# CIN kernel: coefficient table built on the TensorEngine straight into its final row layout with a mask, and the prologue and per-batch schedule rearranged

A Trainium2 kernel in raw Bass, reviewed for correctness before it was run.

## The reference

~~~python
import numpy as np
import jax
import jax.numpy as jnp
def _softmax(x, axis=-1):
    return jax.nn.softmax(x, axis=axis)
def _gelu(x):
    return jax.nn.gelu(x, approximate=True)
def _silu(x):
    return jax.nn.silu(x)
def _sigmoid(x):
    return jax.nn.sigmoid(x)
def _layernorm(x, axis=-1, eps=1e-05):
    m = jnp.mean(x, axis=axis, keepdims=True)
    v = jnp.var(x, axis=axis, keepdims=True)
    return (x - m) / jnp.sqrt(v + eps)
def _scatter_add(tgt, idx, src, axis=0):
    return tgt.at[idx].add(src)
def _segment_sum(src, seg, n):
    return jax.ops.segment_sum(src, seg, n)
kernel_name = 'mk_rec_standalone_d1_rec_r8_6adf0b'
def setup_inputs(seed: int=0):
    np.random.seed(seed)
    _w = jnp.asarray
    def _rec_inputs():
        import jax
        import jax.numpy as jnp
        _rk = jax.random.key(seed)
        r_x = -0.000611745 + 1.00059 * jax.random.normal(jax.random.fold_in(_rk, 1), (512, 39, 64), jnp.float32)
        return r_x
    r_x = _rec_inputs()
    def _L0_rec_setup():
        import jax, jax.numpy as jnp
        import numpy as np
        B, M, D = (1024, 39, 64)
        H1, H2 = (128, 128)
        def _cin_forward(x, Ws):
            x0 = x
            h = x
            outs = []
            for W in Ws:
                h = jnp.einsum('bid,bjd,ijh->bhd', x0, h, W)
                outs.append(h)
            out = jnp.concatenate(outs, axis=1)
            return out.sum(axis=-1)
        key = jax.random.key(seed)
        kx, k0, k1 = jax.random.split(key, 3)
        x = jax.random.normal(kx, (B, M, D), dtype=jnp.float32)
        W0 = jax.random.uniform(k0, (M, M, H1), minval=-0.05, maxval=0.05, dtype=jnp.float32)
        W1 = jax.random.uniform(k1, (M, H1, H2), minval=-0.05, maxval=0.05, dtype=jnp.float32)
        return {'x': x, 'W0': W0, 'W1': W1}
    _L0_rec_all = _L0_rec_setup()
    _L0_rec_in = {k: v for k, v in _L0_rec_all.items() if k in ('W0', 'W1')}
    del _L0_rec_all
    return {'r_x': r_x, 'L0_rec_W0': _L0_rec_in['W0'], 'L0_rec_W1': _L0_rec_in['W1']}
def reference(r_x, L0_rec_W0, L0_rec_W1):
    import jax
    import jax.numpy as jnp
    def _L0_rec_ref(x, W0, W1):
        import jax, jax.numpy as jnp
        import numpy as np
        B, M, D = (1024, 39, 64)
        H1, H2 = (128, 128)
        def _cin_forward(x, Ws):
            x0 = x
            h = x
            outs = []
            for W in Ws:
                h = jnp.einsum('bid,bjd,ijh->bhd', x0, h, W)
                outs.append(h)
            out = jnp.concatenate(outs, axis=1)
            return out.sum(axis=-1)
        return _cin_forward(x, (W0, W1))
    y = _L0_rec_ref(r_x, L0_rec_W0, L0_rec_W1)
    return y
_drawn_inputs = setup_inputs
def setup_inputs(seed=0):
    import zlib
    import numpy as np
    out = dict(_drawn_inputs(seed))
    spreads = {}
    factors = {}
    for name, (base, spread) in spreads.items():
        noise = np.random.default_rng([zlib.crc32(name.encode()), seed]).standard_normal(out[name].shape)
        drawn = base * np.exp(spread * noise) if base else spread * noise
        out[name] = jnp.asarray(drawn.astype(out[name].dtype))
    for name, factor in factors.items():
        out[name] = (out[name] * factor).astype(out[name].dtype)
    return out
~~~

## The kernel before

This version passed the check below.

~~~python
from contextlib import ExitStack
import concourse.bass as bass
from concourse import mybir
F32 = mybir.dt.float32
ALU = mybir.AluOpType
ONE = 20
PLACES = 40
H0 = list(range(20))
H1 = list(range(21, 40))
N0 = list(range(8))
P0 = list(range(8, 20))
P1 = list(range(21, 32))
N1 = list(range(32, 40))
ROWS = 32
ROW0 = (8, 0)
LIST = 230
SLOTS = 115
X_MAIN = 9
X_N1 = 58
X_N0 = 68
X_WORDS = 78
X_PLACES = list(range(11, 20)) + list(range(40)) + list(range(21, 30)) + N1 + [32, 33] + N0 + [0, 1]
COPY0, COPY1 = 9, 11
def lists():
    first = [(32 + i, 32 + (i + k) % 8) for k in (0, 2) for i in range(8)] + [(32 + i, 36 + i) for i in range(4)]
    first += [(i, (i - 9 + k) % 20) for i in range(20) for k in range(10)] + [(10 + i, i) for i in range(10)]
    main = [[(21 + i, 21 + (i + k) % 19) for k in range(10)] for i in range(19)]
    second = [(21 + i, ONE) for i in range(COPY0)] + [(i, (i + k) % 8) for k in (0, 2) for i in range(8)]
    second += sum(main[:9], [])
    second += [(29 + i, ONE) for i in range(COPY1)] + [(i, i + 4) for i in range(4)] + sum(main[9:], [])
    assert len(first) == len(second) == LIST
    return first, second
def is_extra(which, pair):
    return pair[0] in (N0 if which else N1)
def v_tables():
    names = [("A0", l) for l in H0] + [("AN", l) for l in H0] + [("AX", l) for l in N1]
    names += [("B0", l) for l in H1] + [("BN", l) for l in H1] + [("BX", l) for l in N0] + [("ZERO", 0)]
    return {name: i for i, name in enumerate(names)}
def terms(which, pair):
    table = v_tables()
    a, b = pair
    if b == ONE:
        return [(table["ZERO", 0], 0)]
    both = [(a, b)] if a == b else [(a, b), (b, a)]
    if is_extra(which, pair):
        return [(table["BX" if which else "AX", l], m) for l, m in both]
    kept = P1 if which else P0
    return [(table["AB"[which] + ("0" if m in kept else "N"), l], m) for l, m in both]
V_ROWS = len(v_tables())
def cin_kernel(nc: bass.Bass, x: bass.AP, u_list: bass.AP, w1: bass.AP, v_first: bass.AP, v_second: bass.AP,
               w0_t2: bass.AP, c1_x: bass.AP, out: bass.AP):
    P, ALL_PAIRS, _ = x.shape
    HID = w1.shape[2]
    HALF = P // 2
    PAIRS = 32
    UNIT = 8
    GROUP = 4
    B = 2 * PAIRS
    BATCHES = ALL_PAIRS // PAIRS
    BATCH_UNITS = PAIRS // UNIT
    UNITS = ALL_PAIRS // UNIT
    GROUPS = ALL_PAIRS // GROUP
    BATCH_GROUPS = PAIRS // GROUP
    BANK = 512
    PROD_RING = 4
    X_RING = 6
    PROD = UNIT * 2 * LIST
    XU = UNIT * X_WORDS
    WORDS = 53120
    DIRECT_BANKS = 8
    IN_BANK = BANK // HID
    MIXED = (SLOTS + IN_BANK - 1) // IN_BANK
    CROSS = COPY1
    ctx = ExitStack()
    with ctx:
        def sem(name):
            return ctx.enter_context(nc.semaphore(name))
        arena = ctx.enter_context(nc.sbuf_tensor("arena", [P, WORDS], F32))
        psum = ctx.enter_context(nc.psum_tensor("psum", [P, 8 * BANK], F32))
        used = [0]
        def take(words):
            at = used[0]
            used[0] += words
            assert used[0] <= WORDS
            return at
        def view(start, *dims, rows=(0, P)):
            return bass.AP(arena, rows[0] * WORDS + start, [[WORDS, rows[1] - rows[0]]] + [[s, n] for s, n in dims])
        def bank_view(start, *dims, rows=(0, P)):
            return bass.AP(psum, rows[0] * 8 * BANK + start,
                           [[8 * BANK, rows[1] - rows[0]]] + [[s, n] for s, n in dims])
        c0 = take(SLOTS * HID)
        s0 = [take(SLOTS * B) for _ in range(2)]
        prod0 = take(PROD_RING * PROD)
        x0 = take(X_RING * XU)
        w0_t2_0 = take(4 * HID)
        c1_x0 = take(CROSS * HID)
        t2_0 = take(2 * 4 * B)
        stage0 = take(2 * HID)
        out_sb0 = take(2 * HID)
        D_WORDS = ROWS * HID
        d0 = [prod0, prod0 + D_WORDS, prod0 + 2 * D_WORDS, s0[0]]
        w0_t2_second0 = prod0 + 3 * D_WORDS
        c1_x_second0 = w0_t2_second0 + 4 * HID
        assert c1_x_second0 + CROSS * HID <= x0
        v0 = t2_0
        assert v0 + V_ROWS * ROWS <= WORDS
        v_second0 = s0[0] + D_WORDS
        assert v_second0 + V_ROWS * ROWS <= s0[1]
        w1_0 = s0[1]
        u0 = w1_0 + PLACES * HID
        u_raw0 = u0 + 2 * LIST
        assert u_raw0 + 4 * LIST <= prod0
        c_zeroed = sem("c_zeroed")
        u_loaded = [sem(f"u_loaded{i}") for i in range(2)]
        u_ready = sem("u_ready")
        w1_loaded = [sem(f"w1_loaded{i}") for i in range(4)]
        v_loaded = sem("v_loaded")
        v_ready = sem("v_ready")
        out1_loaded = sem("out1_loaded")
        out1_ready = sem("out1_ready")
        direct_filled = sem("direct_filled")
        direct_copied = sem("direct_copied")
        c_landed = sem("c_landed")
        mixed_filled = sem("mixed_filled")
        c_added = sem("c_added")
        x_loaded = [sem(f"x_loaded{i}") for i in range(X_RING)]
        prod_ready = sem("prod_ready")
        copies_ready = sem("copies_ready")
        filled = sem("filled")
        emptied = sem("emptied")
        t2_moved = [sem(f"t2_moved{i}") for i in range(2)]
        batch_done = sem("batch_done")
        staged = sem("staged")
        out_ready = sem("out_ready")
        out_stored = sem("out_stored")
        W1_PIECES = [(0, 8), (8, 16), (16, 28), (28, 40)]
        DIRECT = [(g, which, q) for g in range(PLACES // 4) for which in range(2) for q in range(2)
                  if 4 * g >= ROW0[which] and 4 * g + 4 <= ROW0[which] + ROWS]
        def direct_slots(g, which, q):
            extra = g < 2 if which else g >= 8
            if which:
                return (COPY0 if extra else COPY0 + 16) if q == 0 else (COPY1 if extra else COPY1 + 4)
            return 20 if q == 0 and not extra else 0
        ZEROED = COPY0 + 16
        C_LANDED = 16 * 4 * len(DIRECT)
        FIRST_LIST, SECOND_LIST = lists()
        PAIR_OF = [FIRST_LIST[:SLOTS], SECOND_LIST[:SLOTS], FIRST_LIST[SLOTS:], SECOND_LIST[SLOTS:]]
        def mixed_bank(k):
            return k if k < 8 else k % 4
        COUPLES = [4, 6, 0]
        def couple(g):
            return g % 2 if g < BATCH_GROUPS else g % 3
        def last_user(g):
            earlier = [e for e in range(g) if couple(e) == couple(g)]
            return earlier[-1] if earlier else None
        SUMS_BEHIND = {16: 0, 20: 1, 24: 2, 28: 3}
        PRODUCTS_BEHIND = {7: 0, 10: 1, 13: 2, 16: 3}
        block = ctx.enter_context(nc.Block())
        @block.gpsimd
        def _(pool):
            nc.gpsimd.memset(view(c0, (1, ZEROED * HID)), 0.0).then_inc(c_zeroed, 1)
            for u in range(UNITS):
                x, to = x0 + u % X_RING * XU, prod0 + u % PROD_RING * PROD + LIST
                pool.wait_ge(x_loaded[u % X_RING], 16 * (u // X_RING + 1))
                if u < PROD_RING:
                    pool.wait_ge(c_landed, C_LANDED)
                    pool.wait_ge(out1_ready, 2)
                else:
                    pool.wait_ge(filled, 2 * (u - PROD_RING + 1))
                T, TO = (X_WORDS, UNIT), (2 * LIST, UNIT)
                nc.gpsimd.tensor_copy(view(to, TO, (1, COPY0)), view(x + X_MAIN + 21, T, (1, COPY0)))
                nc.gpsimd.tensor_copy(view(to + SLOTS, TO, (1, COPY1)), view(x + X_MAIN + 29, T, (1, COPY1)))\
                    .then_inc(copies_ready, 1)
        @block.sync
        def _(sp):
            def load_x(u):
                sp.dma_start(view(x0 + u % X_RING * XU, (X_WORDS, UNIT), (1, X_WORDS)),
                             x[:, u * UNIT:(u + 1) * UNIT, :]).then_inc(x_loaded[u % X_RING], 16)
            def load_u(which):
                sp.dma_start(view(u_raw0 + 2 * which * LIST, (1, 2 * LIST)), u_list[which]).then_inc(u_loaded[which], 16)
            def load_w1(i):
                f0, f1 = W1_PIECES[i]
                sp.dma_start(view(w1_0 + f0 * HID, (HID, f1 - f0), (1, HID)), w1[:, f0:f1, :])\
                    .then_inc(w1_loaded[i], 16)
            load_u(1)
            load_w1(0)
            load_u(0)
            for i in range(1, len(W1_PIECES)):
                load_w1(i)
            sp.dma_start(view(v0, (1, V_ROWS * ROWS)), v_first).then_inc(v_loaded, 16)
            sp.dma_start(view(v_second0, (1, V_ROWS * ROWS)), v_second).then_inc(v_loaded, 16)
            sp.wait_ge(c_zeroed, 1)
            for i, (g, which, q) in enumerate(DIRECT):
                sp.wait_ge(direct_copied, i + 1)
                j = direct_slots(g, which, q)
                c = 2 * q + which
                row = ROWS * c + 4 * g - ROW0[which]
                for f in range(4):
                    sp.dma_start(view(c0 + j * HID, (HID, SLOTS - j), (1, HID), rows=(row + f, row + f + 1)),
                                 view(d0[c] + (4 * g - ROW0[which] + f) * HID, (1, HID), rows=(j, SLOTS)))\
                        .then_inc(c_landed, 16)
                if i == 8:
                    sp.dma_start(view(w0_t2_0, (1, 4 * HID)), w0_t2[0]).then_inc(out1_loaded, 16)
                    sp.dma_start(view(w0_t2_second0, (1, 4 * HID)), w0_t2[1]).then_inc(out1_loaded, 16)
                    sp.dma_start(view(c1_x0, (1, CROSS * HID)), c1_x[0]).then_inc(out1_loaded, 16)
                    sp.dma_start(view(c1_x_second0, (1, CROSS * HID)), c1_x[1]).then_inc(out1_loaded, 16)
            for u in range(X_RING):
                load_x(u)
            def gather(n):
                sp.wait_ge(emptied, BATCH_GROUPS * (n + 1))
                if n == 0:
                    sp.wait_ge(c_added, MIXED)
                if n >= 2:
                    sp.wait_ge(batch_done, n - 1)
                for c in range(4):
                    row = ROWS * c + ONE - ROW0[c % 2]
                    sp.dma_start(view(t2_0 + (4 * (n % 2) + c) * B, (1, B), rows=(0, SLOTS)),
                                 view(s0[n % 2], (B, SLOTS), (1, B), rows=(row, row + 1))).then_inc(t2_moved[n % 2], 16)
            def store(n):
                sp.wait_ge(out_ready, n + 1)
                sp.dma_start(out[n * B:(n + 1) * B, :], view(out_sb0, (1, 2 * HID), rows=(0, HALF)))\
                    .then_inc(out_stored, 16)
            for u in range(UNITS):
                if u + X_RING < UNITS:
                    sp.wait_ge(filled, 2 * (u + 1))
                    load_x(u + X_RING)
                n, turn = divmod(u, BATCH_UNITS)
                if turn == BATCH_UNITS - 1:
                    gather(n)
                if turn == 1 and n >= 2:
                    store(n - 2)
            for n in range(BATCHES - 2, BATCHES):
                store(n)
            sp.wait_ge(out_stored, 16 * BATCHES)
        @block.vector
        def _(dve):
            add = nc.vector.tensor_tensor
            mult = nc.vector.tensor_tensor
            for which in (1, 0):
                raw = u_raw0 + 2 * which * LIST
                dve.wait_ge(u_loaded[which], 16)
                add(view(u0 + which * LIST, (1, LIST)), view(raw, (1, LIST)), view(raw + LIST, (1, LIST)), ALU.add)\
                    .then_inc(u_ready, 1)
            dve.wait_ge(v_loaded, 32)
            v = view(v0, (1, V_ROWS * ROWS))
            add(v, v, view(v_second0, (1, V_ROWS * ROWS)), ALU.add).then_inc(v_ready, 1)
            dve.wait_ge(out1_loaded, 64)
            for at, second, words in ((w0_t2_0, w0_t2_second0, 4 * HID), (c1_x0, c1_x_second0, CROSS * HID)):
                w = view(at, (1, words))
                add(w, w, view(second, (1, words)), ALU.add).then_inc(out1_ready, 1)
            def products(u):
                x, to = x0 + u % X_RING * XU, prod0 + u % PROD_RING * PROD
                dve.wait_ge(x_loaded[u % X_RING], 16 * (u // X_RING + 1))
                if u >= PROD_RING:
                    dve.wait_ge(filled, 2 * (u - PROD_RING + 1))
                T, TO = (X_WORDS, UNIT), (2 * LIST, UNIT)
                second = to + LIST
                main, half = x + X_MAIN, x + X_MAIN + 21
                mult(view(to + 20, TO, (10, 20), (1, 10)), view(main, T, (1, 20), (0, 10)),
                     view(x, T, (1, 20), (1, 10)), ALU.mult)
                mult(view(to + 220, TO, (1, 10)), view(main + 10, T, (1, 10)), view(main, T, (1, 10)), ALU.mult)
                mult(view(to, TO, (8, 2), (1, 8)), view(x + X_N1, T, (0, 2), (1, 8)), view(x + X_N1, T, (2, 2), (1, 8)),
                     ALU.mult)
                mult(view(second + 9, TO, (8, 2), (1, 8)), view(x + X_N0, T, (0, 2), (1, 8)),
                     view(x + X_N0, T, (2, 2), (1, 8)), ALU.mult)
                mult(view(to + 16, TO, (LIST + 110, 2), (1, 4)), view(x + X_N1, T, (X_N0 - X_N1, 2), (1, 4)),
                     view(x + X_N1 + 4, T, (X_N0 - X_N1, 2), (1, 4)), ALU.mult)
                mult(view(second + 25, TO, (10, 9), (1, 10)), view(half, T, (1, 9), (0, 10)),
                     view(half, T, (1, 9), (1, 10)), ALU.mult)
                mult(view(second + 130, TO, (10, 10), (1, 10)), view(half + 9, T, (1, 10), (0, 10)),
                     view(half + 9, T, (1, 10), (1, 10)), ALU.mult).then_inc(prod_ready, 1)
            def take_out(n):
                dve.wait_ge(staged, n + 1)
                if n >= 1:
                    dve.wait_ge(out_stored, 16 * n)
                add(view(out_sb0, (1, 2 * HID), rows=(0, HALF)),
                    bank_view((2 + n % 2) * BANK, (1, 2 * HID), rows=(0, HALF)),
                    view(stage0, (1, 2 * HID), rows=(0, HALF)), ALU.add).then_inc(out_ready, 1)
            dve.wait_ge(c_landed, C_LANDED)
            for k in range(MIXED):
                words = min(IN_BANK, SLOTS - IN_BANK * k) * HID
                c = view(c0 + k * BANK, (1, words))
                dve.wait_ge(mixed_filled, k + 1)
                add(c, c, bank_view(mixed_bank(k) * BANK, (1, words)), ALU.add).then_inc(c_added, 1)
                if k in PRODUCTS_BEHIND:
                    products(PRODUCTS_BEHIND[k])
            for u in range(BATCH_UNITS, UNITS):
                n, turn = divmod(u, BATCH_UNITS)
                if turn == 2 and n >= 2:
                    take_out(n - 2)
                products(u)
            for n in range(BATCHES - 2, BATCHES):
                take_out(n)
        @block.scalar
        def _(act):
            for i, (g, which, q) in enumerate(DIRECT):
                act.wait_ge(direct_filled, i + 1)
                nc.scalar.copy(view(d0[2 * q + which] + (4 * g - ROW0[which]) * HID, (1, 4 * HID), rows=(0, SLOTS)),
                               bank_view(i % DIRECT_BANKS * BANK, (1, 4 * HID), rows=(0, SLOTS)))\
                    .then_inc(direct_copied, 1)
            def stage(n):
                act.wait_ge(batch_done, n + 1)
                if n >= 1:
                    act.wait_ge(out_ready, n)
                nc.scalar.copy(view(stage0, (1, 2 * HID), rows=(0, HALF)),
                               bank_view((2 + n % 2) * BANK, (1, 2 * HID), rows=(HALF, P))).then_inc(staged, 1)
            act.wait_ge(c_landed, C_LANDED)
            act.wait_ge(v_ready, 1)
            for g in range(GROUPS):
                n, in_batch = divmod(g, BATCH_GROUPS)
                at = COUPLES[couple(g)] * BANK
                act.wait_ge(filled, g + 1)
                nc.scalar.copy(view(s0[n % 2] + 8 * in_batch, (1, 2), (B, SLOTS), (2, GROUP)),
                               bank_view(at, (BANK, 2), (GROUP, SLOTS), (1, GROUP))).then_inc(emptied, 1)
                if in_batch == 2 and n >= 2:
                    stage(n - 2)
            for n in range(BATCHES - 2, BATCHES):
                stage(n)
        @block.tensor
        def _(pe):
            for i, (g, which, q) in enumerate(DIRECT):
                for piece, (f0, _) in enumerate(W1_PIECES):
                    if 4 * g == f0 and (i == 0 or DIRECT[i - 1][0] != g):
                        pe.wait_ge(w1_loaded[piece], 16)
                if i == 0:
                    pe.wait_ge(u_ready, 1)
                if which == 0:
                    pe.wait_ge(u_ready, 2)
                if i >= DIRECT_BANKS:
                    pe.wait_ge(direct_copied, i - DIRECT_BANKS + 1)
                nc.tensor.matmul(bank_view(i % DIRECT_BANKS * BANK, (1, 4 * HID), rows=(0, SLOTS)),
                                 view(u0 + which * LIST + q * SLOTS, (1, SLOTS)),
                                 view(w1_0 + 4 * g * HID, (1, 4 * HID)), start=True, stop=True).then_inc(direct_filled, 1)
            def mixed(k):
                bank = mixed_bank(k)
                if k < 8:
                    pe.wait_ge(direct_copied, len(DIRECT) - DIRECT_BANKS + k + 1)
                else:
                    pe.wait_ge(c_added, k - 8 + 1 if k < 12 else k - 4 + 1)
                first = [True] * 4
                for j in range(IN_BANK * k, min(IN_BANK * k + IN_BANK, SLOTS)):
                    of = [terms(c % 2, PAIR_OF[c][j]) for c in range(4)]
                    for t in range(2):
                        for c in range(4):
                            if t >= len(of[c]):
                                continue
                            row, m = of[c][t]
                            done = nc.tensor.matmul(
                                bank_view(bank * BANK + j % IN_BANK * HID, (1, HID), rows=(ROWS * c, ROWS * c + ROWS)),
                                view(v0 + row * ROWS, (1, ROWS)), view(w1_0 + m * HID, (1, HID)),
                                start=first[c], stop=True, skip_group_check=True)
                            first[c] = False
                done.then_inc(mixed_filled, 1)
            def sums(g):
                u, turn = divmod(g, 2)
                before = last_user(g)
                if before is not None:
                    pe.wait_ge(emptied, before + 1)
                else:
                    pe.wait_ge(c_added, COUPLES[couple(g)] + 2 if g < BATCH_GROUPS else MIXED)
                if turn == 0:
                    pe.wait_ge(prod_ready, u + 1)
                    pe.wait_ge(copies_ready, u + 1)
                for m in range(GROUP):
                    pair = GROUP * turn + m
                    for r in range(2):
                        rows = (HALF * r, HALF * r + HALF)
                        for c in range(4):
                            which, q = c % 2, c // 2
                            done = nc.tensor.matmul(
                                bank_view((COUPLES[couple(g)] + r) * BANK + m, (GROUP, SLOTS),
                                          rows=(ROWS * c, ROWS * c + ROWS)),
                                view(x0 + u % X_RING * XU + pair * X_WORDS + X_MAIN + ROW0[which], (1, ROWS), rows=rows),
                                view(prod0 + u % PROD_RING * PROD + pair * 2 * LIST + which * LIST + q * SLOTS, (1, SLOTS),
                                     rows=rows), start=True, stop=True)
                done.then_inc(filled, 1)
            def weigh(n, turn):
                at = (2 + n % 2) * BANK
                if turn == 0:
                    pe.wait_ge(emptied, BATCH_GROUPS * (n + 1))
                    if n == 0:
                        pe.wait_ge(c_added, MIXED)
                    if n >= 2:
                        pe.wait_ge(out_ready, n - 1)
                each = -(-SLOTS // BATCH_UNITS)
                for j in range(each * turn, min(each * turn + each, SLOTS)):
                    side = j % 2
                    rows = (HALF * side, HALF * side + HALF)
                    sums_of = view(s0[n % 2] + j * B, (1, B))
                    nc.tensor.matmul(bank_view(at + HID, (1, HID), rows=rows), sums_of, view(c0 + j * HID, (1, HID)),
                                     start=j < 2, stop=True, skip_group_check=True)
                if turn < BATCH_UNITS - 1:
                    return
                if n == 0:
                    pe.wait_ge(out1_ready, 2)
                for j in range(CROSS):
                    side = j % 2
                    nc.tensor.matmul(bank_view(at, (1, HID), rows=(HALF * side, HALF * side + HALF)),
                                     view(s0[n % 2] + j * B, (1, B)), view(c1_x0 + j * HID, (1, HID)),
                                     start=False, stop=True, skip_group_check=True)
                pe.wait_ge(t2_moved[n % 2], 64 * (n // 2 + 1))
                for c in range(4):
                    side = 1 - c % 2
                    done = nc.tensor.matmul(bank_view(at, (1, HID), rows=(HALF * side, HALF * side + HALF)),
                                            view(t2_0 + (4 * (n % 2) + c) * B, (1, B), rows=(0, SLOTS)),
                                            view(w0_t2_0 + c * HID, (1, HID), rows=(0, SLOTS)),
                                            start=False, stop=True, skip_group_check=True)
                done.then_inc(batch_done, 1)
            pe.wait_ge(v_ready, 1)
            for k in range(MIXED):
                mixed(k)
                if k in SUMS_BEHIND:
                    sums(2 * SUMS_BEHIND[k])
                    sums(2 * SUMS_BEHIND[k] + 1)
            for u in range(BATCH_UNITS, UNITS):
                n, turn = divmod(u, BATCH_UNITS)
                sums(2 * u)
                sums(2 * u + 1)
                weigh(n - 1, turn)
            for turn in range(BATCH_UNITS):
                weigh(BATCHES - 1, turn)
def kernel(r_x, L0_rec_W0, L0_rec_W1):
    import numpy as _np
    import concourse.bacc as _bacc
    from concourse import mybir as _mybir
    from concourse.bass_utils import run_bass_kernel_spmd as _run
    x, w0, w1 = (_np.asarray(a) for a in (r_x, L0_rec_W0, L0_rec_W1))
    batch, fields, dim = x.shape
    hid = w0.shape[2]
    f32 = _np.float32
    def field(place):
        return place if place < ONE else place - 1
    by_row = x.reshape(batch // 2, 2, fields, dim).transpose(1, 3, 0, 2).reshape(2 * dim, batch // 2, fields)
    places = _np.ones((2 * dim, batch // 2, PLACES), f32)
    for p in H0 + H1:
        places[:, :, p] = by_row[:, :, field(p)]
    w1_places = _np.zeros((hid, PLACES, w1.shape[2]), f32)
    for p in H0 + H1:
        w1_places[:, p] = w1[field(p)]
    both = lists()
    u_list = _np.zeros((2, hid, 2, LIST), f32)
    w0_t2 = _np.zeros((2, 2 * dim, 4, hid), f32)
    for which in range(2):
        for i, (a, b) in enumerate(both[which]):
            if b == ONE:
                continue
            q, j = divmod(i, SLOTS)
            u_list[which, :, 0, i] = w0[field(a), field(b)]
            if a != b:
                u_list[which, :, 1, i] = w0[field(b), field(a)]
            if not is_extra(which, (a, b)):
                w0_t2[0, j, 2 * q + which] = w0[field(a), field(b)]
                if a != b:
                    w0_t2[1, j, 2 * q + which] = w0[field(b), field(a)]
    c1_x = _np.zeros((2, 128, COPY1, hid), f32)
    for q, first, slots in ((0, 21, range(COPY0)), (1, 29, range(1, COPY1))):
        for j in slots:
            for c in H0:
                c1_x[0, ROWS * (2 * q + 1) + c, j] = w0[field(first + j), field(c)]
                c1_x[1, ROWS * (2 * q + 1) + c, j] = w0[field(c), field(first + j)]
    v = _np.zeros((2, hid, V_ROWS, ROWS), f32)
    for (name, l), row in v_tables().items():
        if name == "ZERO":
            continue
        which = "AB".index(name[0])
        own, far, near, kept = (H1, H0, N0, P1) if which else (H0, H1, N1, P0)
        for r in range(ROWS):
            c = r + ROW0[which]
            if c == ONE:
                continue
            if name[1] == "X":
                full, single = c in near and (c - l) % 2 == 1, False
            elif c in far:
                full, single = True, False
            else:
                full = name[1] == "N" and c in kept and (l not in kept or c > l)
                single = name[1] == "N" and c == l
            if full or single:
                v[0, :, row, r] = w0[field(l), field(c)]
            if full:
                v[1, :, row, r] = w0[field(c), field(l)]
    laid_out = (("x", places[:, :, X_PLACES]), ("u_list", u_list.reshape(2, hid, -1)), ("w1", w1_places),
                ("v_first", v[0].reshape(hid, -1)), ("v_second", v[1].reshape(hid, -1)),
                ("w0_t2", w0_t2.reshape(2, 128, -1)), ("c1_x", c1_x.reshape(2, 128, -1)))
    nc = _bacc.Bacc("TRN2", target_bir_lowering=False, num_devices=1)
    arrays, args = {}, []
    for name, a in laid_out:
        a = _np.ascontiguousarray(a)
        arrays[f"in_{name}"] = a
        args.append(nc.dram_tensor(f"in_{name}", a.shape, _mybir.dt.from_np(a.dtype), kind="ExternalInput").ap())
    out_shape = (batch, w0.shape[2] + w1.shape[2])
    args.append(nc.dram_tensor("out", out_shape, _mybir.dt.float32, kind="ExternalOutput").ap())
    cin_kernel(nc, *args)
    r = _run(nc, [arrays], core_ids=[0])
    return r.results[0]["out"]
~~~

## The change

The coefficient table `c0` used to go through PSUM, a staging area and many small row DMAs. It is now produced with fields on the partitions, eight output columns at a time, so one ScalarE copy per step puts it in its final place. Slots that must not hold a direct product are cleared by a per-row mask instead of a memset. With the staging area gone, the first four product units run ahead of the table work, and the second-layer matmuls are issued in two larger turns per batch, with staging and output moved to match.

~~~diff
--- before.py
+++ after.py
@@ -46,12 +46,17 @@
         return [(table["BX" if which else "AX", l], m) for l, m in both]
     kept = P1 if which else P0
     return [(table["AB"[which] + ("0" if m in kept else "N"), l], m) for l, m in both]
 V_ROWS = len(v_tables())
+MASKED = [(0, 15), (15, 20), (20, COPY0 + 16)]
+def masked_rows(which, q, j):
+    if which:
+        return q == 0 or j < COPY1 + 4
+    return q == 0 and j < 20
 def cin_kernel(nc: bass.Bass, x: bass.AP, u_list: bass.AP, w1: bass.AP, v_first: bass.AP, v_second: bass.AP,
-               w0_t2: bass.AP, c1_x: bass.AP, out: bass.AP):
+               w0_t2: bass.AP, c1_x: bass.AP, mask: bass.AP, out: bass.AP):
     P, ALL_PAIRS, _ = x.shape
-    HID = w1.shape[2]
+    HID = w1.shape[1]
     HALF = P // 2
     PAIRS = 32
     UNIT = 8
     GROUP = 4
@@ -66,12 +71,16 @@
     X_RING = 6
     PROD = UNIT * 2 * LIST
     XU = UNIT * X_WORDS
     WORDS = 53120
-    DIRECT_BANKS = 8
+    DIRECT = HID // 8
+    PIECES = 4
+    PIECE = HID // PIECES
     IN_BANK = BANK // HID
     MIXED = (SLOTS + IN_BANK - 1) // IN_BANK
     CROSS = COPY1
+    TURN = 4
+    TURNS = BATCH_GROUPS // TURN
     ctx = ExitStack()
     with ctx:
         def sem(name):
             return ctx.enter_context(nc.semaphore(name))
@@ -96,32 +105,30 @@
         c1_x0 = take(CROSS * HID)
         t2_0 = take(2 * 4 * B)
         stage0 = take(2 * HID)
         out_sb0 = take(2 * HID)
-        D_WORDS = ROWS * HID
-        d0 = [prod0, prod0 + D_WORDS, prod0 + 2 * D_WORDS, s0[0]]
-        w0_t2_second0 = prod0 + 3 * D_WORDS
-        c1_x_second0 = w0_t2_second0 + 4 * HID
-        assert c1_x_second0 + CROSS * HID <= x0
         v0 = t2_0
         assert v0 + V_ROWS * ROWS <= WORDS
-        v_second0 = s0[0] + D_WORDS
-        assert v_second0 + V_ROWS * ROWS <= s0[1]
+        v_second0 = s0[0]
+        w0_t2_second0 = v_second0 + V_ROWS * ROWS
+        c1_x_second0 = w0_t2_second0 + 4 * HID
+        assert c1_x_second0 + CROSS * HID <= s0[1]
         w1_0 = s0[1]
         u0 = w1_0 + PLACES * HID
         u_raw0 = u0 + 2 * LIST
-        assert u_raw0 + 4 * LIST <= prod0
-        c_zeroed = sem("c_zeroed")
+        mask0 = u_raw0 + 4 * LIST
+        assert mask0 + len(MASKED) <= prod0
         u_loaded = [sem(f"u_loaded{i}") for i in range(2)]
         u_ready = sem("u_ready")
-        w1_loaded = [sem(f"w1_loaded{i}") for i in range(4)]
+        w1_loaded = [sem(f"w1_loaded{i}") for i in range(PIECES)]
         v_loaded = sem("v_loaded")
         v_ready = sem("v_ready")
         out1_loaded = sem("out1_loaded")
         out1_ready = sem("out1_ready")
         direct_filled = sem("direct_filled")
         direct_copied = sem("direct_copied")
-        c_landed = sem("c_landed")
+        mask_loaded = sem("mask_loaded")
+        c_masked = sem("c_masked")
         mixed_filled = sem("mixed_filled")
         c_added = sem("c_added")
         x_loaded = [sem(f"x_loaded{i}") for i in range(X_RING)]
         prod_ready = sem("prod_ready")
@@ -132,18 +139,8 @@
         batch_done = sem("batch_done")
         staged = sem("staged")
         out_ready = sem("out_ready")
         out_stored = sem("out_stored")
-        W1_PIECES = [(0, 8), (8, 16), (16, 28), (28, 40)]
-        DIRECT = [(g, which, q) for g in range(PLACES // 4) for which in range(2) for q in range(2)
-                  if 4 * g >= ROW0[which] and 4 * g + 4 <= ROW0[which] + ROWS]
-        def direct_slots(g, which, q):
-            extra = g < 2 if which else g >= 8
-            if which:
-                return (COPY0 if extra else COPY0 + 16) if q == 0 else (COPY1 if extra else COPY1 + 4)
-            return 20 if q == 0 and not extra else 0
-        ZEROED = COPY0 + 16
-        C_LANDED = 16 * 4 * len(DIRECT)
         FIRST_LIST, SECOND_LIST = lists()
         PAIR_OF = [FIRST_LIST[:SLOTS], SECOND_LIST[:SLOTS], FIRST_LIST[SLOTS:], SECOND_LIST[SLOTS:]]
         def mixed_bank(k):
             return k if k < 8 else k % 4
@@ -152,21 +149,16 @@
             return g % 2 if g < BATCH_GROUPS else g % 3
         def last_user(g):
             earlier = [e for e in range(g) if couple(e) == couple(g)]
             return earlier[-1] if earlier else None
-        SUMS_BEHIND = {16: 0, 20: 1, 24: 2, 28: 3}
-        PRODUCTS_BEHIND = {7: 0, 10: 1, 13: 2, 16: 3}
+        SUMS_BEHIND = {10: 0, 15: 1, 20: 2, 25: 3}
         block = ctx.enter_context(nc.Block())
         @block.gpsimd
         def _(pool):
-            nc.gpsimd.memset(view(c0, (1, ZEROED * HID)), 0.0).then_inc(c_zeroed, 1)
             for u in range(UNITS):
                 x, to = x0 + u % X_RING * XU, prod0 + u % PROD_RING * PROD + LIST
                 pool.wait_ge(x_loaded[u % X_RING], 16 * (u // X_RING + 1))
-                if u < PROD_RING:
-                    pool.wait_ge(c_landed, C_LANDED)
-                    pool.wait_ge(out1_ready, 2)
-                else:
+                if u >= PROD_RING:
                     pool.wait_ge(filled, 2 * (u - PROD_RING + 1))
                 T, TO = (X_WORDS, UNIT), (2 * LIST, UNIT)
                 nc.gpsimd.tensor_copy(view(to, TO, (1, COPY0)), view(x + X_MAIN + 21, T, (1, COPY0)))
                 nc.gpsimd.tensor_copy(view(to + SLOTS, TO, (1, COPY1)), view(x + X_MAIN + 29, T, (1, COPY1)))\
@@ -175,37 +167,25 @@
         def _(sp):
             def load_x(u):
                 sp.dma_start(view(x0 + u % X_RING * XU, (X_WORDS, UNIT), (1, X_WORDS)),
                              x[:, u * UNIT:(u + 1) * UNIT, :]).then_inc(x_loaded[u % X_RING], 16)
-            def load_u(which):
+            def load_w1(i):
+                words = PLACES * PIECE
+                sp.dma_start(view(w1_0 + i * words, (1, words)), w1[i]).then_inc(w1_loaded[i], 16)
+            for which in range(2):
                 sp.dma_start(view(u_raw0 + 2 * which * LIST, (1, 2 * LIST)), u_list[which]).then_inc(u_loaded[which], 16)
-            def load_w1(i):
-                f0, f1 = W1_PIECES[i]
-                sp.dma_start(view(w1_0 + f0 * HID, (HID, f1 - f0), (1, HID)), w1[:, f0:f1, :])\
-                    .then_inc(w1_loaded[i], 16)
-            load_u(1)
-            load_w1(0)
-            load_u(0)
-            for i in range(1, len(W1_PIECES)):
+            for i in range(PIECES):
                 load_w1(i)
             sp.dma_start(view(v0, (1, V_ROWS * ROWS)), v_first).then_inc(v_loaded, 16)
             sp.dma_start(view(v_second0, (1, V_ROWS * ROWS)), v_second).then_inc(v_loaded, 16)
-            sp.wait_ge(c_zeroed, 1)
-            for i, (g, which, q) in enumerate(DIRECT):
-                sp.wait_ge(direct_copied, i + 1)
-                j = direct_slots(g, which, q)
-                c = 2 * q + which
-                row = ROWS * c + 4 * g - ROW0[which]
-                for f in range(4):
-                    sp.dma_start(view(c0 + j * HID, (HID, SLOTS - j), (1, HID), rows=(row + f, row + f + 1)),
-                                 view(d0[c] + (4 * g - ROW0[which] + f) * HID, (1, HID), rows=(j, SLOTS)))\
-                        .then_inc(c_landed, 16)
-                if i == 8:
-                    sp.dma_start(view(w0_t2_0, (1, 4 * HID)), w0_t2[0]).then_inc(out1_loaded, 16)
-                    sp.dma_start(view(w0_t2_second0, (1, 4 * HID)), w0_t2[1]).then_inc(out1_loaded, 16)
-                    sp.dma_start(view(c1_x0, (1, CROSS * HID)), c1_x[0]).then_inc(out1_loaded, 16)
-                    sp.dma_start(view(c1_x_second0, (1, CROSS * HID)), c1_x[1]).then_inc(out1_loaded, 16)
-            for u in range(X_RING):
+            sp.dma_start(view(mask0, (1, len(MASKED))), mask).then_inc(mask_loaded, 16)
+            for u in range(BATCH_UNITS):
+                load_x(u)
+            sp.dma_start(view(w0_t2_0, (1, 4 * HID)), w0_t2[0]).then_inc(out1_loaded, 16)
+            sp.dma_start(view(w0_t2_second0, (1, 4 * HID)), w0_t2[1]).then_inc(out1_loaded, 16)
+            sp.dma_start(view(c1_x0, (1, CROSS * HID)), c1_x[0]).then_inc(out1_loaded, 16)
+            sp.dma_start(view(c1_x_second0, (1, CROSS * HID)), c1_x[1]).then_inc(out1_loaded, 16)
+            for u in range(BATCH_UNITS, X_RING):
                 load_x(u)
             def gather(n):
                 sp.wait_ge(emptied, BATCH_GROUPS * (n + 1))
                 if n == 0:
@@ -226,29 +206,25 @@
                     load_x(u + X_RING)
                 n, turn = divmod(u, BATCH_UNITS)
                 if turn == BATCH_UNITS - 1:
                     gather(n)
-                if turn == 1 and n >= 2:
+                if turn == 2 and n >= 2:
                     store(n - 2)
             for n in range(BATCHES - 2, BATCHES):
                 store(n)
             sp.wait_ge(out_stored, 16 * BATCHES)
         @block.vector
         def _(dve):
             add = nc.vector.tensor_tensor
             mult = nc.vector.tensor_tensor
-            for which in (1, 0):
+            for which in range(2):
                 raw = u_raw0 + 2 * which * LIST
                 dve.wait_ge(u_loaded[which], 16)
                 add(view(u0 + which * LIST, (1, LIST)), view(raw, (1, LIST)), view(raw + LIST, (1, LIST)), ALU.add)\
                     .then_inc(u_ready, 1)
             dve.wait_ge(v_loaded, 32)
             v = view(v0, (1, V_ROWS * ROWS))
             add(v, v, view(v_second0, (1, V_ROWS * ROWS)), ALU.add).then_inc(v_ready, 1)
-            dve.wait_ge(out1_loaded, 64)
-            for at, second, words in ((w0_t2_0, w0_t2_second0, 4 * HID), (c1_x0, c1_x_second0, CROSS * HID)):
-                w = view(at, (1, words))
-                add(w, w, view(second, (1, words)), ALU.add).then_inc(out1_ready, 1)
             def products(u):
                 x, to = x0 + u % X_RING * XU, prod0 + u % PROD_RING * PROD
                 dve.wait_ge(x_loaded[u % X_RING], 16 * (u // X_RING + 1))
                 if u >= PROD_RING:
@@ -275,67 +251,81 @@
                     dve.wait_ge(out_stored, 16 * n)
                 add(view(out_sb0, (1, 2 * HID), rows=(0, HALF)),
                     bank_view((2 + n % 2) * BANK, (1, 2 * HID), rows=(0, HALF)),
                     view(stage0, (1, 2 * HID), rows=(0, HALF)), ALU.add).then_inc(out_ready, 1)
-            dve.wait_ge(c_landed, C_LANDED)
+            products(0)
+            products(1)
+            dve.wait_ge(out1_loaded, 64)
+            for at, second, words in ((w0_t2_0, w0_t2_second0, 4 * HID), (c1_x0, c1_x_second0, CROSS * HID)):
+                w = view(at, (1, words))
+                add(w, w, view(second, (1, words)), ALU.add).then_inc(out1_ready, 1)
+            products(2)
+            products(3)
+            dve.wait_ge(direct_copied, DIRECT)
+            dve.wait_ge(mask_loaded, 16)
+            for i, (j0, j1) in enumerate(MASKED):
+                words = (j1 - j0) * HID
+                c = view(c0 + j0 * HID, (1, words))
+                mult(c, c, view(mask0 + i, (0, words)), ALU.mult).then_inc(c_masked, 1)
+            dve.wait_ge(c_masked, len(MASKED))
             for k in range(MIXED):
                 words = min(IN_BANK, SLOTS - IN_BANK * k) * HID
                 c = view(c0 + k * BANK, (1, words))
                 dve.wait_ge(mixed_filled, k + 1)
                 add(c, c, bank_view(mixed_bank(k) * BANK, (1, words)), ALU.add).then_inc(c_added, 1)
-                if k in PRODUCTS_BEHIND:
-                    products(PRODUCTS_BEHIND[k])
             for u in range(BATCH_UNITS, UNITS):
                 n, turn = divmod(u, BATCH_UNITS)
-                if turn == 2 and n >= 2:
-                    take_out(n - 2)
+                if turn == 1 and n >= 3:
+                    take_out(n - 3)
                 products(u)
-            for n in range(BATCHES - 2, BATCHES):
+            for n in range(BATCHES - 3, BATCHES):
                 take_out(n)
         @block.scalar
         def _(act):
-            for i, (g, which, q) in enumerate(DIRECT):
+            for i in range(DIRECT):
                 act.wait_ge(direct_filled, i + 1)
-                nc.scalar.copy(view(d0[2 * q + which] + (4 * g - ROW0[which]) * HID, (1, 4 * HID), rows=(0, SLOTS)),
-                               bank_view(i % DIRECT_BANKS * BANK, (1, 4 * HID), rows=(0, SLOTS)))\
-                    .then_inc(direct_copied, 1)
+                nc.scalar.copy(view(c0 + 8 * i, (4, 2), (1, 4), (HID, SLOTS)),
+                               bank_view(i % 4 * 2 * BANK, (BANK, 2), (SLOTS, 4), (1, SLOTS))).then_inc(direct_copied, 1)
             def stage(n):
                 act.wait_ge(batch_done, n + 1)
                 if n >= 1:
                     act.wait_ge(out_ready, n)
                 nc.scalar.copy(view(stage0, (1, 2 * HID), rows=(0, HALF)),
                                bank_view((2 + n % 2) * BANK, (1, 2 * HID), rows=(HALF, P))).then_inc(staged, 1)
-            act.wait_ge(c_landed, C_LANDED)
             act.wait_ge(v_ready, 1)
+            act.wait_ge(out1_ready, 2)
             for g in range(GROUPS):
                 n, in_batch = divmod(g, BATCH_GROUPS)
                 at = COUPLES[couple(g)] * BANK
+                if in_batch == 0 and n >= 2:
+                    stage(n - 2)
                 act.wait_ge(filled, g + 1)
                 nc.scalar.copy(view(s0[n % 2] + 8 * in_batch, (1, 2), (B, SLOTS), (2, GROUP)),
                                bank_view(at, (BANK, 2), (GROUP, SLOTS), (1, GROUP))).then_inc(emptied, 1)
-                if in_batch == 2 and n >= 2:
-                    stage(n - 2)
             for n in range(BATCHES - 2, BATCHES):
                 stage(n)
         @block.tensor
         def _(pe):
-            for i, (g, which, q) in enumerate(DIRECT):
-                for piece, (f0, _) in enumerate(W1_PIECES):
-                    if 4 * g == f0 and (i == 0 or DIRECT[i - 1][0] != g):
+            for i in range(DIRECT):
+                if i >= 4:
+                    pe.wait_ge(direct_copied, i - 3)
+                for k in range(8 * i, 8 * i + 8):
+                    piece, at = divmod(k, PIECE)
+                    if at == 0:
                         pe.wait_ge(w1_loaded[piece], 16)
-                if i == 0:
-                    pe.wait_ge(u_ready, 1)
-                if which == 0:
-                    pe.wait_ge(u_ready, 2)
-                if i >= DIRECT_BANKS:
-                    pe.wait_ge(direct_copied, i - DIRECT_BANKS + 1)
-                nc.tensor.matmul(bank_view(i % DIRECT_BANKS * BANK, (1, 4 * HID), rows=(0, SLOTS)),
-                                 view(u0 + which * LIST + q * SLOTS, (1, SLOTS)),
-                                 view(w1_0 + 4 * g * HID, (1, 4 * HID)), start=True, stop=True).then_inc(direct_filled, 1)
+                    for c in range(4):
+                        if k == 0 and c < 2:
+                            pe.wait_ge(u_ready, c + 1)
+                        done = nc.tensor.matmul(
+                            bank_view((i % 4 * 2 + k % 8 // 4) * BANK + k % 4 * SLOTS, (1, SLOTS),
+                                      rows=(ROWS * c, ROWS * c + ROWS)),
+                            view(w1_0 + piece * PLACES * PIECE + ROW0[c % 2] * PIECE + at, (PIECE, ROWS)),
+                            view(u0 + c % 2 * LIST + c // 2 * SLOTS, (1, SLOTS)), start=True, stop=True)
+                done.then_inc(direct_filled, 1)
             def mixed(k):
                 bank = mixed_bank(k)
                 if k < 8:
-                    pe.wait_ge(direct_copied, len(DIRECT) - DIRECT_BANKS + k + 1)
+                    pe.wait_ge(direct_copied, DIRECT - 4 + k // 2 + 1)
                 else:
                     pe.wait_ge(c_added, k - 8 + 1 if k < 12 else k - 4 + 1)
                 first = [True] * 4
                 for j in range(IN_BANK * k, min(IN_BANK * k + IN_BANK, SLOTS)):
@@ -346,9 +336,9 @@
                                 continue
                             row, m = of[c][t]
                             done = nc.tensor.matmul(
                                 bank_view(bank * BANK + j % IN_BANK * HID, (1, HID), rows=(ROWS * c, ROWS * c + ROWS)),
-                                view(v0 + row * ROWS, (1, ROWS)), view(w1_0 + m * HID, (1, HID)),
+                                view(v0 + row * ROWS, (1, ROWS)), view(w1_0 + m * PIECE, (PLACES * PIECE, PIECES), (1, PIECE)),
                                 start=first[c], stop=True, skip_group_check=True)
                             first[c] = False
                 done.then_inc(mixed_filled, 1)
             def sums(g):
@@ -381,16 +371,16 @@
                     if n == 0:
                         pe.wait_ge(c_added, MIXED)
                     if n >= 2:
                         pe.wait_ge(out_ready, n - 1)
-                each = -(-SLOTS // BATCH_UNITS)
+                each = -(-SLOTS // TURNS)
                 for j in range(each * turn, min(each * turn + each, SLOTS)):
                     side = j % 2
                     rows = (HALF * side, HALF * side + HALF)
                     sums_of = view(s0[n % 2] + j * B, (1, B))
                     nc.tensor.matmul(bank_view(at + HID, (1, HID), rows=rows), sums_of, view(c0 + j * HID, (1, HID)),
                                      start=j < 2, stop=True, skip_group_check=True)
-                if turn < BATCH_UNITS - 1:
+                if turn < TURNS - 1:
                     return
                 if n == 0:
                     pe.wait_ge(out1_ready, 2)
                 for j in range(CROSS):
@@ -411,14 +401,14 @@
                 mixed(k)
                 if k in SUMS_BEHIND:
                     sums(2 * SUMS_BEHIND[k])
                     sums(2 * SUMS_BEHIND[k] + 1)
-            for u in range(BATCH_UNITS, UNITS):
-                n, turn = divmod(u, BATCH_UNITS)
-                sums(2 * u)
-                sums(2 * u + 1)
-                weigh(n - 1, turn)
-            for turn in range(BATCH_UNITS):
+            for g in range(BATCH_GROUPS, GROUPS):
+                n, in_batch = divmod(g, BATCH_GROUPS)
+                sums(g)
+                if in_batch % TURN == TURN - 1:
+                    weigh(n - 1, in_batch // TURN)
+            for turn in range(TURNS):
                 weigh(BATCHES - 1, turn)
 def kernel(r_x, L0_rec_W0, L0_rec_W1):
     import numpy as _np
     import concourse.bacc as _bacc
@@ -478,11 +468,19 @@
             if full or single:
                 v[0, :, row, r] = w0[field(l), field(c)]
             if full:
                 v[1, :, row, r] = w0[field(c), field(l)]
-    laid_out = (("x", places[:, :, X_PLACES]), ("u_list", u_list.reshape(2, hid, -1)), ("w1", w1_places),
+    mask = _np.ones((128, len(MASKED)), f32)
+    for c in range(4):
+        for i, (j, _) in enumerate(MASKED):
+            if masked_rows(c % 2, c // 2, j):
+                at = ROWS * c + (N0 if c % 2 else N1)[0] - ROW0[c % 2]
+                mask[ROWS * c:ROWS * c + ROWS, i] = 0
+                mask[at:at + 8, i] = 1
+    w1_pieces = w1_places.reshape(hid, PLACES, 4, -1).transpose(2, 0, 1, 3)
+    laid_out = (("x", places[:, :, X_PLACES]), ("u_list", u_list.reshape(2, hid, -1)), ("w1", w1_pieces.reshape(4, hid, -1)),
                 ("v_first", v[0].reshape(hid, -1)), ("v_second", v[1].reshape(hid, -1)),
-                ("w0_t2", w0_t2.reshape(2, 128, -1)), ("c1_x", c1_x.reshape(2, 128, -1)))
+                ("w0_t2", w0_t2.reshape(2, 128, -1)), ("c1_x", c1_x.reshape(2, 128, -1)), ("mask", mask))
     nc = _bacc.Bacc("TRN2", target_bir_lowering=False, num_devices=1)
     arrays, args = {}, []
     for name, a in laid_out:
         a = _np.ascontiguousarray(a)
~~~

## The check

The check is the build for the chip, then a run in the instruction-level simulator with its race detector on. The run must end, and the outputs must be finite and agree with the reference within bounds. The ways it can end:

A. it passes
B. a data race: two accesses to the same memory (SBUF, PSUM or DRAM) that nothing orders, a PSUM bank conflict among them
C. a semaphore race: a wait that different increments can meet, or an increment or clear that is not ordered with a wait and can change what the wait sees
D. deadlock or hang: instructions wait on each other for ever, whether the build finds the cycle, the simulator stops, or the run times out
E. NaN or inf turns up in an output or on the way
F. wrong values: finite, but they differ from the reference by more than the check allows
G. a read of memory that was never written or still holds another tile's data, or an access out of bounds
H. the build refuses the kernel: no space, an operand or instruction that the hardware rules do not allow, or a check of the builder such as low-precision accumulation
I. the chip stops the program with an error

## The review, before the run

**Direct layout.** `w1_places.reshape(hid, PLACES, 4, -1).transpose(2, 0, 1, 3)` gives four pieces of 40×32. The stationary view starts at `piece * PLACES * PIECE + ROW0[c % 2] * PIECE + at` with step 32, so it reads places ROW0..ROW0+31 for output column k. Each quadrant c receives [32, 115]. Four columns fill 460 of a bank's 512 words, and the ScalarE copy reads exactly those. Its destination `c0 + 8 * i` with `(4, 2), (1, 4), (HID, SLOTS)` peaks at word 14719 of 14720, so all of `c0` is written. Every matmul has `start=True` on its own columns, the pattern `sums` already uses.

**Mixed operand.** `(PLACES * PIECE, PIECES), (1, PIECE)` restores column order piece·32+at. It is a three-dimensional moving operand against the two-dimensional output `(1, HID)`. Both have 128 elements per partition, but the earlier kernel had no such matmul. This place deserves the least trust, as a possible builder shape check.

**Mask.** The old zero ranges on rows outside the extra places were which 0/q 0: 0–19, which 1/q 0: 0–24 and which 1/q 1: 0–14. `masked_rows` over (0,15), (15,20), (20,25) gives the same ranges. The kept rows are 24–31 (places 32–39) for which 0 and 0–7 for which 1. Slots paired with `ONE` have zero `u_list`, so the kept rows hold zero there. The in-place multiply is followed by `dve.wait_ge(c_masked, len(MASKED))` before the adds.

**PSUM in the prologue.** Direct step i takes banks 2(i%4) and 2(i%4)+1. `direct_copied >= i - 3` covers copy i−4. `mixed(k)` for k<8 waits for 13 + k//2, which covers copy 12 + k//2, the last user of bank k. The first sums wait for 6 or 8 adds on banks 4–7, and g=8 waits for all 29 before banks 0 and 1.

**SBUF aliasing.**
- `s0[0]` holds `v_second` and the two second halves, ending at 19680 < 22080. ScalarE waits `v_ready` 1 and `out1_ready` 2 before writing it.
- `s0[1]` holds `w1`, `u` and the mask, ending at 28583 < 29440. Its first write follows filled 9. That is behind every mixed matmul in PE order, and behind the mask reads through `c_added`.
- `prod0` no longer aliases anything, so dropping Pool's `c_landed` and `out1_ready` waits is safe.
- `t2` lies over `v0`. `gather(0)` still waits for `c_added` 29.

**Loads.** Each `w1` piece has its own semaphore, waited at k = 0, 32, 64, 96. List 0 is added first, then list 1, matching the PE waits `c + 1`. `v_loaded` 32 and `out1_loaded` 64 are full totals.

**Batch schedule.** 115 slots split as 58 + 57, and `weigh(n-1, 1)` precedes the sums of batch n+1. `filled` 8n+1 therefore proves that `s0[n % 2]` was read by `weigh(n-2)`, which itself waited for the gather.
- `stage(n-2)`, ahead of g=8n, needs `batch_done` n−1, reached after `sums(8n-1)`. It also needs `take_out(n-3)`, which DVE runs before `products(4n+1)`.
- `take_out(n-2)` runs before `products(4n+5)` and needs `store(n-3)`, issued at SP u=4n−2.
- SP blocks in `store(n-2)` at u=4n+2 until that `take_out`. It has already loaded x through unit 4n+8, and `products(4n+4)` needs only filled 8n+2.
- `weigh(n, 0)` waits `out_ready` n−1. It stands after `sums(8n+11)`, which uses unit 4n+5, so that `take_out` has already run.
- Tail: DVE runs `take_out` 5, 6, 7. SP's `store(5)` at u=30 needs `take_out(5)`, which needs only `stage(5)` and stores 0–4. `gather(7)` follows, then stages 6 and 7 and stores 6 and 7. No cycle.

**Output buffers.** `stage0` is guarded by `out_ready` n, `out_sb0` by `out_stored` 16n, and banks 2 and 3 by `out_ready` n−1.

**Numerics.** Everything stays float32. The direct contraction is still over the 128 hidden units, and the mask multiplies by exactly 0 or 1.

A 0.87, B 0.03, C 0.01, D 0.02, E 0.01, F 0.02, G 0.01, H 0.03, I 0.00

Forecast: A

## The result

The version passed the check. It also gave the right result on a Trainium2 chip.

## Why

No run with a part left out is shown. The slips below are read from the code, and each is marked not run.

**Direct layout.** Step i computes columns 8i to 8i+7. The matmul writes column k to bank `(i % 4 * 2 + k % 8 // 4)` at word `k % 4 * SLOTS`. The ScalarE copy reads `(BANK, 2), (SLOTS, 4), (1, SLOTS)` and writes `(4, 2), (1, 4), (HID, SLOTS)`. Bank h and place c therefore land at column 8i + 4h + c. Exchanging the pairs `(4, 2)` and `(1, 4)` on the destination alone would, if the build took it, permute the eight columns and give finite, wrong values (not run).

**PSUM handover.** Step i reuses the two banks of step i−4, and `pe.wait_ge(direct_copied, i - 3)` is met only once copy i−4 is done. Before `mixed(k)` with k<8, the last copy to read bank k is number 12 + k//2, and the wait is for 13 + k//2. The old form, with 16 steps and 8 banks put in, would give 9 + k. For k = 0 that is 9, which does not cover copy 12, so PE could write bank 0 while ScalarE reads it (not run).

**Mask.** The three ranges break at 15, 20 and 25 because the quadrants differ:
- c = 0 clears slots 0–19.
- c = 1 clears slots 0–24.
- c = 3 clears slots 0–14.
- c = 2 clears none.

The eight extra rows keep 1, and their slots paired with `ONE` carry zero `u_list`. Joining the first two ranges would also clear slots 15–19 of c = 3 in its other 24 rows, a wrong-value fault (not run).

**Mask before adds.** The multiplies and the adds run on the same engine, and both touch slots 0–24 of `c0`. `dve.wait_ge(c_masked, len(MASKED))` separates them. The Trainium skill's page "VectorE: DVE Perf Modes" reports that a read after a write on that engine is not made safe by program order.

**Freed and reused SBUF.** Pool lost its `c_landed` and `out1_ready` waits. That is sound because nothing is staged in `prod0` any more; the second halves now lie in `s0[0]`, up to word 19680 of 22080. In the old place, `w0_t2_second0` began 12288 words into `prod0`, inside the ring slot of unit 3, and Pool would now write there with no wait for the adds that read it (not run). On the new place, `act.wait_ge(out1_ready, 2)` holds ScalarE back. DVE's order, through `c_added` and `filled`, seems to imply the same, so that line may be only a second guard.

**Two turns per batch.** Slots 0–57 and 58–114 of batch n are weighed in batch n+1 after its fourth and eighth sums, and those of the last batch after all sums. The `start=j < 2` matmuls fall in turn 0. The sums in between use banks 0, 1 and 4–7, never 2 or 3, so the open accumulation is undisturbed. The last turn comes before the next batch's first sums, so ScalarE's `filled` wait covers the reads of `s0`.

**Waits in a ring.** ScalarE's copy g = 8n stands behind `stage(n-2)`, which needs `take_out(n-3)`. DVE runs that ahead of `products(4n+1)`. To get there it needs `products(4n)`, hence `filled` 8n−6, and PE has already passed `sums(8n-1)`. Meanwhile SP stops at u = 4n−2 at the latest, in `store(n-3)`, with x loaded through unit 4n+4, or through the last unit. In every batch but the last, `weigh(n, 0)` asks for `out_ready` n−1 only after `sums(8n+11)`, whose unit 4n+5 DVE multiplies after `take_out(n-2)`. For the last batch it waits for `take_out(5)`, which DVE runs after its last products and which needs `stage(5)` and the stores up to `store(4)`.

**Mixed operand.** The moving view `(PLACES * PIECE, PIECES), (1, PIECE)` restores column order, and the build took it against a flat output.

**Not settled.** One pass does not show which waits are necessary, nor whether the new order is faster.

## On a chip

The chip run gave the right result on these inputs; one run does not rule out a fault that depends on timing. In general a simulator pass need not show the chip's PSUM bits at kernel start, which the Trainium skill's page "PSUM — Partial Sum Buffer" says persist from earlier kernels; here every bank's first matmul in each quadrant has `start` set, as the code shows. Nothing shown gives the time on the chip.

## The review in hindsight

The forecast was right. Since the change moved data, aliases and waits at once, the deciding steps were the counts: 13 + k//2 against the last reader of bank k, the equality of the old and new zero ranges, and the trip-by-trip order of `take_out`, `stage`, `store` and `weigh`, with the tail batches included.

Two points were thinner. The mixed operand was named as deserving the least trust, with only "Both have 128 elements per partition" in its favour; the build settled it. The split of 115 slots into 58 + 57 was checked for reads of `s0`, but not for the accumulation left open between the turns. `start=j < 2` and `COUPLES = [4, 6, 0]` answer that: the start lies in turn 0, and sums never touch banks 2 or 3.

## What to carry to other kernels

When a staging area is removed and waits go with it, list everything that lived in that memory, find its new place, and find the wait that now guards the new place. When a bank-reuse pattern changes from one bank per step to two, work out again who last reads each bank instead of carrying the old count over. When work on several in-order engines is regrouped, write for each wait the trip at which its increment is issued and what stands in front of it, down to the last batches.
